# Two attention layers with an FP4 feed-forward block and routed experts

A Trainium2 kernel in raw Bass, and a series of changes to it. Each change is traced through the code, then its result is given.

The kernel runs in stages, each with its own `nc.Block()`: weight preparation, normalisation with the q, k and v projections, a feed-forward block on FP4-rounded activations, attention, a between stage with router, a second attention and the experts. `normalise_project` walks `CHUNKS` = 8 chunks of 512 tokens. In it the scalar engine and Pool split q and k into three bf16 parts, and the sync queue stores these in the DRAM tensors `q0` and `k0`. The part buffers alternate by chunk parity, and `parts[1]` lies in the memory of `sb["o"]`. Semaphores primed with `START` = 1 count the finished steps, and `load_operands` on the sync queue later brings the parts of one batch into `qp` and `kp`.

## The inputs

The reference program's inputs, by name, type and shape:

~~~text
L0_attn_query: float32 [4, 1024, 128]
L0_attn_key: float32 [4, 256, 128]
L0_attn_value: float32 [4, 256, 128]
L0_attn_in_proj_weight: float32 [384, 128]
L0_attn_out_proj_weight: float32 [128, 128]
L0_ffn_w_gate: float32 [352, 128]
L0_ffn_w_up: float32 [352, 128]
L0_ffn_w_down: float32 [128, 352]
L1_attn_Wq: float32 [128, 128]
L1_attn_Wk: float32 [128, 128]
L1_attn_Wv: float32 [128, 128]
L1_attn_Wo: float32 [128, 128]
L1_attn_bo: float32 [128]
L1_attn_Wconv: float32 [128, 128, 3]
L1_ffn_gate_w: float32 [128, 8]
L1_ffn_bias: float32 [8]
L1_ffn_up_w: float32 [8, 128, 512]
L1_ffn_up_b: float32 [8, 512]
L1_ffn_down_w: float32 [8, 512, 128]
L1_ffn_down_b: float32 [8, 128]
L1_ffn_sw_up: float32 [128, 512]
L1_ffn_sb_up: float32 [512]
L1_ffn_sw_down: float32 [512, 128]
L1_ffn_sb_down: float32 [128]
~~~

## The kernel

This version passes the check below. Parts that the changes do not touch are left out, as marked.

~~~python
from contextlib import ExitStack
import concourse.bass as bass
from concourse import mybir
ALU = mybir.AluOpType
ACT = mybir.ActivationFunctionType
F32 = mybir.dt.float32
BF16 = mybir.dt.bfloat16
I32 = mybir.dt.int32
U32 = mybir.dt.uint32
AX = mybir.AxisListType
P = 128
B, T, E = 4, 1024, 128
H, D = 16, 8
TILES = B * T // P
CHUNK = 512
CHUNKS = B * T // CHUNK
CT = CHUNK // P
INNER = 352
FPB = 16
STRIDE = 3
KEYS1 = 1 + (T - STRIDE) // STRIDE + 1
EXPERTS, HID = 8, 512
HT = HID // P
GH = 4
GROUPS = H // GH
PARTS = 3
PROWS = 6 * D
KROWS = 2 * PROWS
VW = 32
EPS = 1e-5
LOW0 = -1e30
LOW1 = -1e9
EXPONENT = 0x7F800000
MAGIC = 1.5 * 2.0 ** 22
START = 1
TUNING = [(8, 2800, 600, 1500, 1000), (10, 2800, 600, 2400, 1000)]
FIXED = 48
COUNTS = {
    "project": """
        xn_ready xq_steps xn_turned xnt_copied q_projected k_projected v_projected xq_turned xqt_copied
        qk_copied heads_done rests_done middles_done tails_done v_copied
        q_stored0 q_stored1 k_stored0 k_stored1""",
    "ffn": """
        operand_cleared x_staged gate_up_done silu_done hidden_steps hq_turned hqt_copied down_done y_added""",
    "attention": """
        scores_ready maxima_done split_steps maxima_turned maxima_copied maxima_stored scores_t_ready
        exp_done pv_done v_staged o_copied o_turned inverse_done o_done""",
    "between": """
        o_staged o_turned ot_copied projected x_added stats_done moment_steps root_steps xn_ready
        xn_turned xnt_copied xnt_saved q_projected q_copied split_steps q_stored logits_done conv_done
        conv_copied k_projected k_copied v_projected v_copied k_stored router_steps sigmoid_done
        conv_split""",
    "experts": """
        x_staged o_staged up_done gelu_done down_done expert_done o_turned ot_copied projected
        bias_steps part_added expert_added res_steps res_ready out_stored""",
}
COUNTS["attention0"] = COUNTS["attention1"] = COUNTS.pop("attention")
def prime(sp, semaphores):
    for semaphore in semaphores.values():
        sp.sem_inc(semaphore, START)
def wait_apart(eng, semaphore, value, passed):
    eng.wait_ge(semaphore, value)
    eng.sem_inc(passed, 1)
# ... lines 64 to 72 left out
def fp4_round(eng, x, v, m, scale, inverse, out, step, base, out_free=None):
# ... lines 74 to 84 left out
    eng.wait_ge(step, base + 5)
    if out_free is not None:
        eng.wait_ge(*out_free)
    return eng.tensor_tensor(out, v, scale.unsqueeze(2).broadcast_to(wide), ALU.mult)
def prepare_weights(nc, io, sb):
    with ExitStack() as ctx:
        def tmp(name, shape, dt=F32):
            return ctx.enter_context(nc.sbuf_tensor(name, shape, dt))
        def sem(name):
            return ctx.enter_context(nc.semaphore(name))
        NB = (6 * P + INNER) // FPB
# ... lines 96 to 101 left out
        gt = [ctx.enter_context(nc.psum_tensor(f"wt_psum{i}", [P, 512], F32)) for i in range(3)]
# ... lines 103 to 105 left out
        built, shaped, w_step, w_turned, w_copied = (
            sem("built"), sem("shaped"), sem("w_step"), sem("w_turned"), sem("w_copied"))
        operands_set = sem("operands_set")
        flat = wn[:, :, :].rearrange("p a b -> p (a b)")
        FULL = INNER // P * P
        REST = INNER - FULL
        block = ctx.enter_context(nc.Block())
        @block.sync
        def _(sp):
            for counts in sb["counts"].values():
                prime(sp, counts)
            x_view = io["x"].rearrange("b (g p) e -> p (b g) e", p=P)
            for b in range(B):
# ... lines 119 to 144 left out
        def _(pool):
# ... lines 146 to 163 left out
            for r in range(STRIDE):
                m = sb["mask_s1"][:, r, :]
                pool.affine_select(out=m, in_=m, compare_op=ALU.is_ge, fill=LOW1, base=r,
                                   pattern=[[-STRIDE, m.shape[1]]], channel_multiplier=1).then_inc(shaped, 1)
            m = sb["mask_t1"][:, :]
            pool.affine_select(out=m, in_=m, compare_op=ALU.is_ge, fill=LOW1, base=0,
                               pattern=[[1, m.shape[1]]], channel_multiplier=-STRIDE).then_inc(shaped, 1)
            for n in range(2):
                pool.memset(sb["vh"][n][:, :, :, D:D + 1], 1.0).then_inc(shaped, 1)
            pool.tensor_copy(sb["iota8"][:, :], sb["iota8i"][:, :]).then_inc(shaped, 1)
            pool.wait_ge(shaped, 4 + STRIDE + 1 + 2 + 1)
            for s in range(GROUPS):
                pool.memset(sb["kp"][s][KROWS:KROWS + PARTS, :, :], 1.0).then_inc(operands_set, 1)
                pool.wait_ge(operands_set, s + 1)
            pool.wait_ge(moment_steps, 6)
            pool.tensor_scalar(var[:, :], var[:, :], 1.0, EPS, ALU.mult, ALU.add).then_inc(root_steps, 1)
            pool.wait_ge(root_steps, 1)
            pool.tensor_tensor(sb["rstd"][:, :], var[:, :], sb["minus_half"][:, 0:TILES], ALU.pow).then_inc(root_steps, 1)
        @block.vector
        def _(dve):
            dve.memset(flat, 0.0).then_inc(w_zero, 1)
            for g in range(TILES):
                if g % (T // P) == 0:
                    dve.wait_ge(x_in[g // (T // P)], 16)
                dve.bn_stats(stats[:, g, :], sb["x"][:, g, :]).then_inc(stats_done, 1)
            dve.wait_ge(stats_done, TILES)
            moments(dve, stats, sb["mean"][:, :], var[:, :], mtmp[:, :], moment_steps, 0)
            dve.wait_ge(w_in, 16 * 7)
            fp4_scales(dve, wn[:, :, :], wam[:, :], wsc[:, :], winv[:, :], w_step, 0)
            fp4_round(dve, wn[:, :, :], wv[:, :, :], wm[:, :, :], wsc[:, :], winv[:, :], wn[:, :, :],
                      w_step, 4).then_inc(w_step, 1)
        @block.tensor
        def _(pe):
            pe.wait_ge(shaped, 2)
            pe.wait_ge(w_step, 10)
            for n in range(2):
                for t in range(3):
                    last = pe.transpose(gt[n][:, t * P:(t + 1) * P], flat[:, (3 * n + t) * P:(3 * n + t + 1) * P],
                                        sb["ident"][:, :])
                last.then_inc(w_turned, 1)
            for t in range(3):
                cols = min(P, INNER - t * P)
                last = pe.transpose(gt[2][0:cols, t * P:(t + 1) * P],
                                    flat[:, 6 * P + t * P:6 * P + t * P + cols], sb["ident"][:, :])
            last.then_inc(w_turned, 1)
        @block.scalar
        def _(act):
            act.wait_ge(w_turned, 1)
            act.activation(sb["wg"][:, :], gt[0][:, 0:INNER], ACT.Copy).then_inc(w_copied, 1)
            act.wait_ge(w_turned, 2)
            act.activation(sb["wu"][:, :], gt[1][:, 0:INNER], ACT.Copy).then_inc(w_copied, 1)
            act.wait_ge(w_turned, 3)
            act.activation(sb["wd"][:, 0:2, :], gt[2][:, 0:FULL].rearrange("p (t n) -> p t n", n=P),
                           ACT.Copy).then_inc(w_copied, 1)
            act.activation(sb["wd"][0:REST, 2, :], gt[2][0:REST, FULL:FULL + P], ACT.Copy).then_inc(w_copied, 1)
def moments(dve, stats, mean, var, tmp, step, base):
# ... lines 220 to 227 left out
    dve.scalar_tensor_tensor(var, var, 1.0 / (2 * n_half), tmp, ALU.mult, ALU.add).then_inc(step, 1)
def split_parts(pool, x, rest, parts, step, base, passed):
    pool.tensor_scalar(parts[:, 0, :], x, 1.0, 0.0, ALU.mult, ALU.add).then_inc(step, 1)
    pool.wait_ge(step, base + 1)
    pool.tensor_tensor(rest, x, parts[:, 0, :], ALU.subtract).then_inc(step, 1)
    wait_apart(pool, step, base + 2, passed)
    pool.tensor_scalar(parts[:, 1, :], rest, 1.0, 0.0, ALU.mult, ALU.add).then_inc(step, 1)
    pool.wait_ge(step, base + 3)
    pool.tensor_tensor(parts[:, 2, :], rest, parts[:, 1, :], ALU.subtract).then_inc(step, 1)
K_ROW_PARTS = (0, 0, 0, 1, 1, 2)
Q_ROW_PARTS = ((0, 3), (3, 2), (5, 1))
LOADS = 2 * (len(Q_ROW_PARTS) + 1)
Q_STORES, K_STORES = 16 * PARTS, 16 * len(K_ROW_PARTS)
def store_parts(sp, where, rows, parts, first, count, stored):
    for row, part in enumerate(rows):
        dst = where[:, row, :, :, bass.ds(first, count)].rearrange("g d a t -> g (d a) t")
        sp.dma_start(dst, parts[:, part, :]).then_inc(stored, 16)
def load_operands(sp, sb, dram, layer, keys, b, g):
    loaded = sb["loaded"][layer][g]
    for odd in range(2):
        r0 = PROWS * odd
        for product, n in Q_ROW_PARTS:
            src = dram[f"q{layer}"][2 * g + odd, 0:n, :, :, bass.ds(b * T, T)].rearrange("n d a t -> (n d) a t")
            sp.dma_start(sb["qp"][g][r0 + product * D:r0 + (product + n) * D, odd:GH:2, 0:T], src).then_inc(loaded, 16)
        src = dram[f"k{layer}"][2 * g + odd, :, :, :, bass.ds(b * keys, keys)].rearrange("n d a t -> (n d) a t")
        sp.dma_start(sb["kp"][g][r0:r0 + PROWS, :, 0:keys], src).then_inc(loaded, 16)
def normalise_project(nc, sb, dram):
    with ExitStack() as ctx:
        def tmp(name, shape, dt=F32):
            return ctx.enter_context(nc.sbuf_tensor(name, shape, dt))
        def bank(name):
            return ctx.enter_context(nc.psum_tensor(name, [P, 512], F32))
        NB = CHUNK // FPB
# ... lines 261 to 264 left out
        rest = [tmp(f"n_rest{i}", [P, CHUNK]) for i in range(2)]
        parts = [[tmp(f"n_parts{i}", [P, PARTS, CHUNK], BF16) for i in range(2)]]
        spare = sb["o"][:, :, :].rearrange("p a e -> p (a e)").bitcast(BF16)
        parts.append([spare[:, i * PARTS * CHUNK:(i + 1) * PARTS * CHUNK].rearrange("p (r t) -> p r t", r=PARTS)
                      for i in range(2)])
        p_xn, p_xq, p_v = bank("n_pxn"), bank("n_pxq"), bank("n_pv")
        p_qk = [bank("n_pq"), bank("n_pk")]
        s = sb["counts"]["project"]
        blocks = lambda a: a[:, :].rearrange("p (a b) -> p a b", b=FPB)
        X = sb["x"]
        block = ctx.enter_context(nc.Block())
        @block.vector
        def _(dve):
            with dve.Fori(0, CHUNKS) as n:
                dve.wait_ge(s["xn_turned"], START + n)
                for t in range(CT):
                    dve.tensor_scalar(xn[:, t * P:(t + 1) * P], X[:, bass.ds(n * CT + t, 1), :],
                                      sb["mean"][:, bass.ds(n * CT + t, 1)], sb["rstd"][:, bass.ds(n * CT + t, 1)],
                                      ALU.subtract, ALU.mult).then_inc(s["xn_ready"], 1)
                dve.wait_ge(s["xn_ready"], START + (n + 1) * CT)
                fp4_scales(dve, blocks(xn), am[:, :], sc[:, :], inv[:, :], s["xq_steps"], START + n * 10)
                fp4_round(dve, blocks(xn), blocks(xv), blocks(xm), sc[:, :], inv[:, :], blocks(xq),
                          s["xq_steps"], START + n * 10 + 4, (s["xq_turned"], START + n)).then_inc(s["xq_steps"], 1)
        @block.gpsimd
        def _(pool):
            with pool.Fori(0, CHUNKS // 2) as pair:
                for par in range(2):
                    n = 2 * pair + par
                    for i in range(2):
                        pool.wait_ge(s["qk_copied"], START + 2 * n + i + 1)
                        pool.wait_ge(s["heads_done"], START + 2 * n + i + 1)
                        pool.wait_ge(s["tails_done"], START + 2 * n)
                        pool.tensor_tensor(rest[i][:, :], qk[i][:, :], parts[par][i][:, 0, :], ALU.subtract)\
                            .then_inc(s["rests_done"], 1)
                    for i in range(2):
                        pool.wait_ge(s["rests_done"], START + 2 * n + i + 1)
                        pool.wait_ge(s["middles_done"], START + 2 * n + i + 1)
                        pool.tensor_tensor(parts[par][i][:, 2, :], rest[i][:, :], parts[par][i][:, 1, :], ALU.subtract)\
                            .then_inc(s["tails_done"], 1)
        @block.sync
        def _(sp):
            with sp.Fori(0, CHUNKS // 2) as pair:
                for par in range(2):
                    n = 2 * pair + par
                    for i, (where, rows, stored) in enumerate((("q0", range(PARTS), "q_stored"),
                                                               ("k0", K_ROW_PARTS, "k_stored"))):
                        sp.wait_ge(s["middles_done"], START + 2 * n + i + 1)
                        sp.wait_ge(s["tails_done"], START + 2 * n + i + 1)
                        store_parts(sp, dram[where], rows, parts[par][i], n * CHUNK, CHUNK,
                                    s[f"{stored}{par}"])
            sp.wait_ge(s["q_stored0"], START + Q_STORES * CHUNKS // 2)
            sp.wait_ge(s["k_stored0"], START + K_STORES * CHUNKS // 2)
        @block.tensor
        def _(pe):
            def turn_xn(n):
                pe.wait_ge(s["xn_ready"], START + (n + 1) * CT)
                pe.wait_ge(s["xnt_copied"], START + n)
                for t in range(CT):
                    last = pe.transpose(p_xn[:, t * P:(t + 1) * P], xn[:, t * P:(t + 1) * P], sb["ident"][:, :])
                last.then_inc(s["xn_turned"], 1)
            def turn_xq(n):
                pe.wait_ge(s["xq_steps"], START + (n + 1) * 10)
                pe.wait_ge(s["xqt_copied"], START + n)
                for t in range(CT):
                    last = pe.transpose(p_xq[:, t * P:(t + 1) * P], xq[:, t * P:(t + 1) * P], sb["ident"][:, :])
                last.then_inc(s["xq_turned"], 1)
            def project(n):
                pe.wait_ge(s["xnt_copied"], START + n + 1)
                for i, done in enumerate(("q_projected", "k_projected")):
                    pe.wait_ge(s["heads_done"], START + 2 * n)
                    pe.matmul(p_qk[i][:, :], sb["wqkv"][:, i * E:(i + 1) * E], xnt[:, :],
                              start=True, stop=True).then_inc(s[done], 1)
                pe.wait_ge(s["v_copied"], START + n)
                for t in range(CT):
                    last = pe.matmul(p_v[:, t * P:(t + 1) * P], xnt[:, t * P:(t + 1) * P],
                                     sb["wqkv"][:, 2 * E:3 * E], start=True, stop=True)
                last.then_inc(s["v_projected"], 1)
            turn_xn(0)
            project(0)
            with pe.Fori(1, CHUNKS) as n:
                turn_xn(n)
                turn_xq(n - 1)
                project(n)
            turn_xq(CHUNKS - 1)
        @block.scalar
        def _(act):
            def copy_xn(n):
                act.wait_ge(s["xn_turned"], START + n + 1)
                act.wait_ge(s["v_projected"], START + n)
                act.activation(xnt[:, :], p_xn[:, :], ACT.Copy).then_inc(s["xnt_copied"], 1)
            def copy_xq(n):
                act.wait_ge(s["xq_turned"], START + n + 1)
                act.activation(sb["big"][:, bass.ds(n * CHUNK, CHUNK)], p_xq[:, :], ACT.Copy)\
                    .then_inc(s["xqt_copied"], 1)
            def project(pair, par):
                n = 2 * pair + par
                for i, (done, stored, count, scale) in enumerate((("q_projected", "q_stored", Q_STORES, D ** -0.5),
                                                                  ("k_projected", "k_stored", K_STORES, 1.0))):
                    act.wait_ge(s[done], START + n + 1)
                    act.wait_ge(s["rests_done"], START + 2 * n)
                    act.activation(qk[i][:, :], p_qk[i][:, :], ACT.Copy, scale=scale).then_inc(s["qk_copied"], 1)
                    act.wait_ge(s[f"{stored}{par}"], START + count * pair)
                    act.activation(parts[par][i][:, 0, :], p_qk[i][:, :], ACT.Copy, scale=scale)\
                        .then_inc(s["heads_done"], 1)
                act.wait_ge(s["v_projected"], START + n + 1)
                act.activation(sb["v0"][:, bass.ds(n * CT, CT), :],
                               p_v[:, :].rearrange("p (t f) -> p t f", f=P), ACT.Copy).then_inc(s["v_copied"], 1)
                for i in range(2):
                    act.wait_ge(s["rests_done"], START + 2 * n + i + 1)
                    act.activation(parts[par][i][:, 1, :], rest[i][:, :], ACT.Copy).then_inc(s["middles_done"], 1)
            copy_xn(0)
            project(0, 0)
            copy_xn(1)
            copy_xq(0)
            project(0, 1)
            with act.Fori(1, CHUNKS // 2) as pair:
                for par in range(2):
                    n = 2 * pair + par
                    copy_xn(n)
                    copy_xq(n - 1)
                    project(pair, par)
            copy_xq(CHUNKS - 1)
def quantised_ffn(nc, sb, dram):
    with ExitStack() as ctx:
        def tmp(name, shape, dt=F32):
            return ctx.enter_context(nc.sbuf_tensor(name, shape, dt))
        def bank(name):
            return ctx.enter_context(nc.psum_tensor(name, [P, 512], F32))
        NB = INNER // FPB
        REST = INNER % P
        PAIRS = TILES // 2
        xs = tmp("f_xs", [P, 2 * P])
        act_gate = tmp("f_silu", [P, 2 * INNER])
        h, hv, hm, hq = (tmp(n, [P, 2 * NB, FPB]) for n in ("f_h", "f_v", "f_m", "f_hq"))
        am, sc, inv = (tmp(n, [P, 2 * NB]) for n in ("f_am", "f_sc", "f_inv"))
        hqt = tmp("f_hqt", [P, 2, 3, P])
        p_gate = [bank(f"f_pg{i}") for i in range(2)]
        p_up = [bank(f"f_pu{i}") for i in range(2)]
        p_turn = [bank(f"f_pt{i}") for i in range(2)]
        p_down = bank("f_pd")
        s = sb["counts"]["ffn"]
        HS = 2 + 4 + 6
        flat = lambda a: a[:, :, :].rearrange("p a b -> p (a b)")
        block = ctx.enter_context(nc.Block())
        @block.sync
        def _(sp):
            sp.wait_ge(sb["counts"]["project"]["q_stored1"], START + Q_STORES * CHUNKS // 2)
            sp.wait_ge(sb["counts"]["project"]["k_stored1"], START + K_STORES * CHUNKS // 2)
            sp.wait_ge(sb["later_in"], 16 * sb["later_loads"])
            for g in range(GROUPS):
                sp.wait_ge(s["operand_cleared"], START + g + 1)
                load_operands(sp, sb, dram, 0, T, 0, g)
        @block.gpsimd
        def _(pool):
            def stage(i):
                pool.wait_ge(s["gate_up_done"], START + 2 * i)
                pool.tensor_copy(xs[:, :], sb["big"][:, bass.ds(i * 2 * P, 2 * P)]).then_inc(s["x_staged"], 1)
            for g in range(GROUPS):
                stage(g)
                pool.memset(sb["qp"][g][0:KROWS, :, :], 0.0).then_inc(s["operand_cleared"], 1)
            with pool.Fori(GROUPS, PAIRS) as i:
                stage(i)
        @block.tensor
        def _(pe):
            def gate_up(i, first=False):
                pe.wait_ge(s["x_staged"], START + i + 1)
                for u in range(2):
                    if not first:
                        pe.wait_ge(s["silu_done"], START + 2 * (i - 1) + u + 1)
                        pe.wait_ge(s["hidden_steps"], START + HS * (i - 1) + u + 1)
# ... lines 435 to 465 left out
        def _(act):
            def silu(i, first=False):
                for u in range(2):
                    act.wait_ge(s["gate_up_done"], START + 2 * i + u + 1)
                    if not first:
                        act.wait_ge(s["hidden_steps"], START + HS * (i - 1) + u + 1)
                    act.activation(act_gate[:, u * INNER:(u + 1) * INNER], p_gate[u][:, 0:INNER], ACT.Silu)\
                        .then_inc(s["silu_done"], 1)
            def copy(i):
                act.wait_ge(s["down_done"], START + i)
                for u in range(2):
                    act.wait_ge(s["hq_turned"], START + 2 * i + u + 1)
                    act.activation(hqt[:, u, 0:2, :], p_turn[u][:, 0:2 * P].rearrange("p (k n) -> p k n", n=P),
                                   ACT.Copy).then_inc(s["hqt_copied"], 1)
                    act.activation(hqt[0:REST, u, 2, :], p_turn[u][0:REST, 2 * P:3 * P], ACT.Copy)\
                        .then_inc(s["hqt_copied"], 1)
            silu(0, first=True)
            silu(1)
            with act.Fori(1, PAIRS - 1) as i:
                copy(i - 1)
                silu(i + 1)
            copy(PAIRS - 2)
            copy(PAIRS - 1)
        @block.vector
        def _(dve):
            step = s["hidden_steps"]
            def add(i):
                dve.wait_ge(s["down_done"], START + i + 1)
                xt = sb["x"][:, bass.ds(2 * i, 2), :]
                dve.tensor_tensor(xt, xt, p_down[:, 0:2 * P].rearrange("p (a e) -> p a e", e=E), ALU.add)\
                    .then_inc(s["y_added"], 1)
            def hidden(i, with_add=True):
                base = START + HS * i
                for u in range(2):
                    dve.wait_ge(s["silu_done"], START + 2 * i + u + 1)
                    dve.tensor_tensor(flat(h)[:, u * INNER:(u + 1) * INNER], act_gate[:, u * INNER:(u + 1) * INNER],
                                      p_up[u][:, 0:INNER], ALU.mult).then_inc(step, 1)
                dve.wait_ge(step, base + 2)
                fp4_scales(dve, h[:, :, :], am[:, :], sc[:, :], inv[:, :], step, base + 2)
                if with_add:
                    add(i - 2)
                fp4_round(dve, h[:, :, :], hv[:, :, :], hm[:, :, :], sc[:, :], inv[:, :], hq[:, :, :],
                          step, base + 6, (s["hq_turned"], START + 2 * i)).then_inc(step, 1)
            hidden(0, with_add=False)
            hidden(1, with_add=False)
            with dve.Fori(2, PAIRS) as i:
                hidden(i)
            add(PAIRS - 2)
            add(PAIRS - 1)
class Geometry:
# ... lines 516 to 547 left out
    def pair_cost(self, st):
        return 2 * (CHUNK - st["off"] + FIXED + (st["mask"][1] + FIXED if st["mask"] else 0))
    def halves(self, st):
        return [(st["off"], CHUNK)] if st["off"] >= CHUNK // 2 else [(st["off"], CHUNK // 2), (CHUNK // 2, CHUNK)]
    def batch_schedule(self, first, last):
# ... lines 553 to 561 left out
        def weigh(before, half):
# ... lines 563 to 565 left out
            if half < len(halves):
                put(4 * (halves[half][1] - halves[half][0] + FIXED), "weigh", g, n, half)
                if st["last"] and half == len(halves) - 1:
                    put(0, "end", g, st["c"], 0)
                    out.append((now + self.out_time, ("turn_out", g, st["c"], 0)))
                    out.append((now + self.out_time + self.scale_time, ("scale_out", g, st["c"], 0)))
        before = None
        for g in range(GROUPS):
            starts.append(now)
            for n, st in enumerate(self.steps):
                for pair in range(2):
                    put(self.pair_cost(st), "pair", g, n, pair)
                    if before:
                        weigh(before, pair)
                before = (g, n)
            put(0, "next_load", g, 0, 0)
# ... lines 582 to 586 left out
        for g in range(1, GROUPS if last else GROUPS + 2):
            for k in range(self.F):
                if (g == 1 and k < self.lead) or (g == GROUPS + 1 and k >= self.lead):
                    continue
                at = starts[g - 1] + length * (sum(cost[:k]) - sum(cost[:self.lead])) / sum(cost)
# ... lines 592 to 597 left out
def attention(nc, sb, dram, layer):
    geo = Geometry(layer)
    F, S = geo.F, geo.S
# ... lines 601 to 603 left out
    with ExitStack() as ctx:
        def tmp(name, shape, dt=F32):
            return ctx.enter_context(nc.sbuf_tensor(f"a{layer}_{name}", shape, dt))
        def sem(name):
            return ctx.enter_context(nc.semaphore(f"a{layer}_{name}"))
        RING = 3
# ... lines 610 to 617 left out
        p_s = [ctx.enter_context(nc.psum_tensor(f"a{layer}_ps{i}", [P, 512], F32)) for i in range(2)]
        p_st = [ctx.enter_context(nc.psum_tensor(f"a{layer}_pst{i}", [P, 2, 512], F32)) for i in range(2)]
        p_o = ctx.enter_context(nc.psum_tensor(f"a{layer}_po", [P, 512], F32))
        p_turn = ctx.enter_context(nc.psum_tensor(f"a{layer}_pt", [P, 512], F32))
        s = sb["counts"][f"attention{layer}"]
        block = ctx.enter_context(nc.Block())
        def batches(eng, body):
# ... lines 625 to 628 left out
        def _(sp):
            def run(b, schedule, last):
                for what, g, k, part in schedule:
                    n = b * GROUPS + g
                    if what == "copy_max":
                        sp.wait_ge(s["maxima_copied"], START + n + 1)
                        sp.dma_start(sb["qp"][g % GROUPS][KROWS:KROWS + PARTS, :, :].rearrange("r j t -> r (j t)"),
                                     top_rows[:, :]).then_inc(s["maxima_stored"], 16)
                    if what == "next_load" and not last:
                        sp.wait_ge(s["scores_t_ready"], START + 2 * S * (n + 1))
                        load_operands(sp, sb, dram, layer, geo.keys, b + 1, g)
            run(0, geo.batch_schedule(True, False), True)
            batches(sp, run)
        @block.gpsimd
        def _(pool):
            def stage(b, g):
                n = b * GROUPS + g
                kt, full = geo.key_tiles, geo.keys // P
                f0 = g % GROUPS * GH * D
                v0 = (b if isinstance(g, int) and g < GROUPS else b + 1) * kt
                dst = sb["vh"][g % 2]
                last = pool.tensor_copy(dst[:, 0:full, :, 0:D],
# ... lines 651 to 661 left out
            def run(b, schedule, last):
                for g in range(GROUPS):
                    if last and g >= GROUPS - 2:
                        continue
                    pool.wait_ge(s["pv_done"], START + S * (b * GROUPS + g + 1))
                    stage(b, g + 2)
            batches(pool, run)
        VS = 1 if geo.keys % P == 0 else 2
        @block.tensor
        def _(pe):
            def fill(b, g, k):
                f, slot = geo.fills[k], g % GROUPS
                at = (b * GROUPS + g) * F + k
                if k == 0:
                    pe.wait_ge(sb["loaded"][layer][slot], 16 * LOADS * (b + g // GROUPS + 1))
                if not (isinstance(b, int) and g == 0 and k < 2):
                    pe.wait_ge(s["maxima_done"], START + at - 1)
                bank, w, nh = p_s[(g * F + k) % 2], f["width"], len(f["heads"])
# ... lines 680 to 685 left out
                for i, j in enumerate(f["heads"]):
                    last = pe.matmul(bank[:, i * room:i * room + w],
                                     sb["qp"][slot][0:KROWS, j, f["qt"] * P:(f["qt"] + 1) * P],
                                     sb["kp"][slot][0:KROWS, j // 2, f["k0"]:f["k0"] + w],
                                     start=not f["mask"], stop=True, skip_group_check=True)
                last.then_inc(s["scores_ready"], 1)
            def pair(b, g, k, half, local):
                st, slot = geo.steps[k], g
                n = b * GROUPS + g
                if k == 0 and half == 0:
                    pe.wait_ge(s["maxima_stored"], START + 16 * (n + 1))
                pe.wait_ge(s["exp_done"], START + 2 * (b * GROUPS * S + local) + half - (1 if local or half else 0))
# ... lines 698 to 704 left out
                for i in range(2):
                    last = pe.matmul(p_st[half][0:st["rows"], i, off:CHUNK],
                                     sb["kp"][slot][0:KROWS + PARTS, half, st["kt"] * P:st["kt"] * P + st["rows"]],
                                     sb["qp"][slot][0:KROWS + PARTS, 2 * half + i,
                                                    st["c"] * CHUNK + off:(st["c"] + 1) * CHUNK],
# ... lines 710 to 767 left out
        def _(act):
            def run(b, schedule, last):
                for what, g, k, part in schedule:
                    n = b * GROUPS + g
                    if what == "copy_max":
                        act.wait_ge(s["maxima_turned"], START + n + 1)
                        act.wait_ge(s["maxima_stored"], START + 16 * n)
                        act.activation(top_rows[:, :], p_turn[0:top_rows.shape[0], 0:P // 2].bitcast(BF16), ACT.Copy)\
                            .then_inc(s["maxima_copied"], 1)
                    if what == "pair":
                        st, local = geo.steps[k], g * S + k
                        if part == 0:
                            act.wait_ge(s["pv_done"], START + b * GROUPS * S + max(0, local - RING + 1))
                        act.wait_ge(s["scores_t_ready"], START + 2 * (b * GROUPS * S + local) + part + 1)
                        act.activation(probs[local % RING][0:st["rows"], 2 * part:2 * part + 2, st["off"]:CHUNK],
                                       p_st[part][0:st["rows"], :, st["off"]:CHUNK], ACT.Exp)\
                            .then_inc(s["exp_done"], 1)
                    if what == "end":
                        act.wait_ge(s["pv_done"], START + S * n + 1 + max(
                            i for i, st in enumerate(geo.steps) if st["c"] == k))
                        act.wait_ge(s["o_turned"], START + 2 * n + k)
                        act.activation(o_raw[:, :], p_o[:, :], ACT.Copy).then_inc(s["o_copied"], 1)
            run(0, geo.batch_schedule(True, False), True)
            batches(act, run)
# ... lines 792 to 840 left out
def between_layers(nc, sb, dram):
    BT = T // P
    KT = -(-KEYS1 // P)
    with ExitStack() as ctx:
        def tmp(name, shape, dt=F32):
            return ctx.enter_context(nc.sbuf_tensor("b_" + name, shape, dt))
        def bank(name):
            return ctx.enter_context(nc.psum_tensor("b_" + name, [P, 512], F32))
# ... lines 849 to 862 left out
        RS = 1 + 2 * BT + 9
        X = sb["x"]
# ... lines 865 to 876 left out
        def _(pool):
            pool.memset(sb["wexp"][:, :, EXPERTS:EXPERTS + 1], 1.0)
            def root(n):
                wait_apart(pool, s["moment_steps"], START + 6 * (n + 1), sb["passed"])
                pool.tensor_scalar(var[:, :], var[:, :], 1.0, EPS, ALU.mult, ALU.add).then_inc(s["root_steps"], 1)
                pool.wait_ge(s["root_steps"], START + 2 * n + 1)
                pool.tensor_tensor(rstd[:, :], var[:, :], sb["minus_half"][:, 0:CT], ALU.pow)\
                    .then_inc(s["root_steps"], 1)
            def chunk(following, n, b, c, more=False):
                if following is not None:
                    root(following)
                pool.wait_ge(s["q_copied"], START + n + 1)
                wait_apart(pool, s["q_stored"], START + Q_STORES * (2 * b), sb["passed"])
                split_parts(pool, qf[:, :], rest[:, :], q_parts[c][:, :, :], s["split_steps"], START + 4 * n,
                            sb["passed"])
                pool.wait_ge(s["split_steps"], START + 4 * n + 4)
            def batch(b):
                pool.wait_ge(s["k_copied"], START + b + 1)
                wait_apart(pool, s["k_stored"], START + K_STORES * b, sb["passed"])
                split_parts(pool, kf[:, :], rest[:, 0:KEYS1], k_parts[:, :, :], s["conv_split"], START + 4 * b,
                            sb["passed"])
                pool.wait_ge(s["conv_split"], START + 4 * b + 4)
            root(0)
            run(pool, chunk, batch)
        @block.sync
        def _(sp):
            def store(b):
                for c in range(2):
                    n = 2 * b + c
                    sp.wait_ge(s["split_steps"], START + 4 * (n + 1))
                    store_parts(sp, dram["q1"], range(PARTS), q_parts[c], b * T + c * CHUNK, CHUNK, s["q_stored"])
                sp.wait_ge(s["conv_split"], START + 4 * (b + 1))
                store_parts(sp, dram["k1"], K_ROW_PARTS, k_parts, b * KEYS1, KEYS1, s["k_stored"])
            store(0)
            sp.wait_ge(s["q_stored"], START + Q_STORES * 2)
            sp.wait_ge(s["k_stored"], START + K_STORES)
            for g in range(GROUPS):
                load_operands(sp, sb, dram, 1, KEYS1, 0, g)
            with sp.Fori(1, B) as b:
                store(b)
            sp.wait_ge(s["q_stored"], START + Q_STORES * CHUNKS)
            sp.wait_ge(s["k_stored"], START + K_STORES * B)
        @block.tensor
        def _(pe):
            def turn_o(n):
# ... lines 922 to 925 left out
                last.then_inc(s["o_turned"], 1)
            def project(n):
                pe.wait_ge(s["ot_copied"], START + n + 1)
                pe.wait_ge(s["x_added"], START + n)
                for t in range(CT):
                    last = pe.matmul(p_y[:, t * P:(t + 1) * P], o_t[:, t * P:(t + 1) * P], sb["wout"][:, :],
                                     start=True, stop=True)
                last.then_inc(s["projected"], 1)
# ... lines 934 to 953 left out
            def batch(b):
# ... lines 955 to 961 left out
                pe.matmul(p_k[:, 0:KEYS1], sb["wk1"][:, :], kct[:, :], start=True, stop=True)\
                    .then_inc(s["k_projected"], 1)
                pe.wait_ge(s["v_copied"], START + 2 * b)
                for t in range(KT):
                    rows = min(P, KEYS1 - t * P)
# ... lines 967 to 973 left out
        def _(act):
# ... lines 975 to 990 left out
            def batch(b):
# ... lines 992 to 1000 left out
                act.activation(sb["v1"][:, bass.ds(b * KT, full), :],
                               p_v[:, 0:full * P].rearrange("p (t f) -> p t f", f=P), ACT.Copy)\
                    .then_inc(s["v_copied"], 1)
                rows = KEYS1 - full * P
                act.activation(sb["v1"][0:rows, bass.ds(b * KT + full, 1), :],
                               p_v[0:rows, full * P:(full + 1) * P].rearrange("p (t f) -> p t f", f=P), ACT.Copy)\
                    .then_inc(s["v_copied"], 1)
                act.wait_ge(s["router_steps"], START + RS * b + 1)
                act.activation(sig[:, :, :], logit[:, :, :], ACT.Sigmoid).then_inc(s["sigmoid_done"], 1)
# ... lines 1010 to 1012 left out
        def _(dve):
# ... lines 1014 to 1050 left out
            def batch(b):
# ... lines 1052 to 1060 left out
                for t in range(BT):
                    dve.max_index(where[:, t, :], top[:, t, :], sig[:, t, :]).then_inc(step, 1)
                at = base + 1 + 2 * BT
                dve.wait_ge(step, START + at)
                dve.tensor_copy(where_f[:, :, :], where[:, :, 0:2]).then_inc(step, 1)
                dve.tensor_tensor(den[:, :], top[:, :, 0], top[:, :, 1], ALU.add).then_inc(step, 1)
                dve.wait_ge(step, START + at + 2)
# ... lines 1068 to 1085 left out
def experts(nc, sb, out):
    ALL = EXPERTS + 1
    UPS = ALL * HT
    with ExitStack() as ctx:
        def tmp(name, shape, dt=F32):
            return ctx.enter_context(nc.sbuf_tensor("e_" + name, shape, dt))
        def bank(name):
            return ctx.enter_context(nc.psum_tensor("e_" + name, [P, 512], F32))
        UR, HR, BEHIND = 3, 4, 2
# ... lines 1095 to 1103 left out
        RES = 4 + 2
        X = sb["x"]
# ... lines 1106 to 1108 left out
        def _(pool):
            def stage_x(n, par):
                pool.tensor_copy(xc[par][:, :], sb["big"][:, bass.ds(n * CHUNK, CHUNK)]).then_inc(s["x_staged"], 1)
            def stage_o(n):
                pool.wait_ge(s["o_turned"], START + n)
                pool.tensor_copy(o_st[:, :].rearrange("p (t e) -> p t e", e=E),
                                 sb["o"][:, bass.ds(n * CT, CT), :]).then_inc(s["o_staged"], 1)
            for n in range(2):
                stage_x(n, n)
                stage_o(n)
            with pool.Fori(1, CHUNKS // 2) as i:
                for par in range(2):
                    pool.wait_ge(s["up_done"], START + UPS * (2 * i + par - 1))
                    stage_x(2 * i + par, par)
                    stage_o(2 * i + par)
        @block.tensor
        def _(pe):
            def chunk(n, par):
                for k in range(UPS + BEHIND):
                    if k < UPS:
# ... lines 1129 to 1163 left out
        def _(act):
            with act.Fori(0, CHUNKS) as n:
                for k in range(UPS):
                    act.wait_ge(s["up_done"], START + UPS * n + k + 1)
                    act.wait_ge(s["down_done"], START + UPS * n + max(0, k - HR + 1))
                    act.activation(hidden[k % HR][:, :], p_up[k % UR][:, :], ACT.Gelu,
                                   bias=sb["upb"][:, k // HT, k % HT:k % HT + 1]).then_inc(s["gelu_done"], 1)
                    if k == HT + 1:
                        act.wait_ge(s["o_turned"], START + n + 1)
                        act.wait_ge(s["projected"], START + n)
                        act.activation(o_t[:, :], p_t[:, :], ACT.Copy).then_inc(s["ot_copied"], 1)
# ... lines 1175 to 1177 left out
                def weight(t, e):
                    return sb["wexp"][:, bass.ds(n * CT + t, 1), e:e + 1].rearrange("p a e -> p (a e)")
# ... lines 1180 to 1217 left out
        def _(sp):
            with sp.Fori(0, CHUNKS) as n:
                sp.wait_ge(s["res_ready"], START + CT * (n + 1))
                sp.dma_start(out_view[:, bass.ds(n * CT, CT), :], res[:, :, :]).then_inc(s["out_stored"], 16)
            sp.wait_ge(s["out_stored"], START + 16 * CHUNKS)
def build(nc, io, out):
    with ExitStack() as ctx:
        sb = {}
        def keep(name, shape, dt=F32):
            sb[name] = ctx.enter_context(nc.sbuf_tensor(name, shape, dt))
# ... lines 1228 to 1232 left out
        sb["qp"] = [ctx.enter_context(nc.sbuf_tensor(f"qp{i}", [KROWS + PARTS, GH, T], BF16)) for i in range(GROUPS)]
        sb["kp"] = [ctx.enter_context(nc.sbuf_tensor(f"kp{i}", [KROWS + PARTS, GH // 2, T], BF16)) for i in range(GROUPS)]
        sb["vh"] = [ctx.enter_context(nc.sbuf_tensor(f"vh{i}", [P, T // P, GH, VW], F32)) for i in range(2)]
# ... lines 1236 to 1254 left out
        sb["counts"] = {stage: {n: ctx.enter_context(nc.semaphore(f"{stage}_{n}")) for n in names.split()}
                        for stage, names in COUNTS.items()}
        sb["loaded"] = [[ctx.enter_context(nc.semaphore(f"loaded{layer}_{g}")) for g in range(GROUPS)]
                        for layer in range(2)]
        sb["passed"] = ctx.enter_context(nc.semaphore("passed"))
        sb["later_in"] = ctx.enter_context(nc.semaphore("later_in"))
        sb["experts_in"] = ctx.enter_context(nc.semaphore("experts_in"))
        dram = {f"{name}{layer}": nc.dram_tensor(f"{name}{layer}_parts", [2 * GROUPS, rows, D, 2, B * n], BF16,
# ... lines 1263 to 1272 left out
def kernel(**inputs):
# ... lines 1274 to 1296 left out
    io = {k: nc.dram_tensor("in_" + k, v.shape, mybir.dt.from_np(v.dtype), kind="ExternalInput").ap()
          for k, v in arrays.items()}
    out = nc.dram_tensor("out", (B, T, E), F32, kind="ExternalOutput").ap()
# ... lines 1300 to 1303 left out
~~~

## The check

Each version is built for the chip and then run in the instruction-level simulator with its race detector on. The run must end, and the outputs must be finite and agree with the reference within bounds. A version can fail by a data race (a PSUM bank conflict among them), a semaphore race, a deadlock, NaN or inf, wrong values, a read of memory that it has not written, or a refusal by the build. The simulator fills memory that was never written with NaN and refuses most reads of bytes that still belong to an earlier tile.

## Change 1, to the kernel above

~~~diff
--- before.py
+++ after.py
@@ -312,8 +312,9 @@
                         sp.wait_ge(s["tails_done"], START + 2 * n + i + 1)
                         store_parts(sp, dram[where], rows, parts[par][i], n * CHUNK, CHUNK,
                                     s[f"{stored}{par}"])
-            sp.wait_ge(s["q_stored0"], START + Q_STORES * CHUNKS // 2)
-            sp.wait_ge(s["k_stored0"], START + K_STORES * CHUNKS // 2)
+            for par in range(2):
+                sp.wait_ge(s[f"q_stored{par}"], START + Q_STORES * CHUNKS // 2)
+                sp.wait_ge(s[f"k_stored{par}"], START + K_STORES * CHUNKS // 2)
         @block.tensor
         def _(pe):
             def turn_xn(n):
@@ -408,8 +409,6 @@
         block = ctx.enter_context(nc.Block())
         @block.sync
         def _(sp):
-            sp.wait_ge(sb["counts"]["project"]["q_stored1"], START + Q_STORES * CHUNKS // 2)
-            sp.wait_ge(sb["counts"]["project"]["k_stored1"], START + K_STORES * CHUNKS // 2)
             sp.wait_ge(sb["later_in"], 16 * sb["later_loads"])
             for g in range(GROUPS):
                 sp.wait_ge(s["operand_cleared"], START + g + 1)
~~~

The waits on `q_stored1` and `k_stored1` move from the head of the sync queue in `quantised_ffn` to the end of the one in `normalise_project`, beside those on `q_stored0` and `k_stored0`. Two things are to be checked: whether every `load_operands` call for layer 0 follows the landing of both parities' stores, and whether all four semaphores reach their awaited totals within `normalise_project`.

Loads for layer 0 are issued by `sp`, in the `for g in range(GROUPS)` loop of `quantised_ffn` and in the `next_load` branch of `attention`. The four waits now stand on that same queue ahead of both, behind the `sp.Fori(0, CHUNKS // 2)` loop that issues every store. The Trainium skill's page "DMA: Bandwidth & Descriptors" states that a semaphore wait happens on the issuing sequencer before a DMA is dispatched. No load leaves before all four totals are met.

Each parity has `CHUNKS // 2` = 4 chunks. `store_parts` issues 3 DMAs of 16 per chunk for q and 6 for k. The semaphores climb from 1 to 1 + 4 × 48 = 193 and 1 + 4 × 96 = 385, exactly the awaited values, so each total needs every store of its parity.

The store loop waits only for `middles_done` and `tails_done`. The scalar engine asks for `START + count * pair` with `pair` at most 3, which is 145 and 289, supplied by stores of earlier trips. No store needs anything behind the new waits, so all four totals are reached.

Verdict: it passes the check.

Result: the version passed the check.

## Change 2, on top of change 1

~~~diff
--- before.py
+++ after.py
@@ -38,8 +38,7 @@
 COUNTS = {
     "project": """
         xn_ready xq_steps xn_turned xnt_copied q_projected k_projected v_projected xq_turned xqt_copied
-        qk_copied heads_done rests_done middles_done tails_done v_copied
-        q_stored0 q_stored1 k_stored0 k_stored1""",
+        qk_copied heads_done rests_done middles_done tails_done v_copied q_stored k_stored""",
     "ffn": """
         operand_cleared x_staged gate_up_done silu_done hidden_steps hq_turned hqt_copied down_done y_added""",
     "attention": """
@@ -310,11 +309,9 @@
                                                                ("k0", K_ROW_PARTS, "k_stored"))):
                         sp.wait_ge(s["middles_done"], START + 2 * n + i + 1)
                         sp.wait_ge(s["tails_done"], START + 2 * n + i + 1)
-                        store_parts(sp, dram[where], rows, parts[par][i], n * CHUNK, CHUNK,
-                                    s[f"{stored}{par}"])
-            for par in range(2):
-                sp.wait_ge(s[f"q_stored{par}"], START + Q_STORES * CHUNKS // 2)
-                sp.wait_ge(s[f"k_stored{par}"], START + K_STORES * CHUNKS // 2)
+                        store_parts(sp, dram[where], rows, parts[par][i], n * CHUNK, CHUNK, s[stored])
+            sp.wait_ge(s["q_stored"], START + Q_STORES * CHUNKS)
+            sp.wait_ge(s["k_stored"], START + K_STORES * CHUNKS)
         @block.tensor
         def _(pe):
             def turn_xn(n):
@@ -357,14 +354,14 @@
                 act.wait_ge(s["xq_turned"], START + n + 1)
                 act.activation(sb["big"][:, bass.ds(n * CHUNK, CHUNK)], p_xq[:, :], ACT.Copy)\
                     .then_inc(s["xqt_copied"], 1)
-            def project(pair, par):
-                n = 2 * pair + par
+            def project(n, par):
                 for i, (done, stored, count, scale) in enumerate((("q_projected", "q_stored", Q_STORES, D ** -0.5),
                                                                   ("k_projected", "k_stored", K_STORES, 1.0))):
                     act.wait_ge(s[done], START + n + 1)
                     act.wait_ge(s["rests_done"], START + 2 * n)
                     act.activation(qk[i][:, :], p_qk[i][:, :], ACT.Copy, scale=scale).then_inc(s["qk_copied"], 1)
-                    act.wait_ge(s[f"{stored}{par}"], START + count * pair)
+                    if not (isinstance(n, int) and n == 0):
+                        act.wait_ge(s[stored], START + count * (n - 1))
                     act.activation(parts[par][i][:, 0, :], p_qk[i][:, :], ACT.Copy, scale=scale)\
                         .then_inc(s["heads_done"], 1)
                 act.wait_ge(s["v_projected"], START + n + 1)
@@ -377,13 +374,13 @@
             project(0, 0)
             copy_xn(1)
             copy_xq(0)
-            project(0, 1)
+            project(1, 1)
             with act.Fori(1, CHUNKS // 2) as pair:
                 for par in range(2):
                     n = 2 * pair + par
                     copy_xn(n)
                     copy_xq(n - 1)
-                    project(pair, par)
+                    project(n, par)
             copy_xq(CHUNKS - 1)
 def quantised_ffn(nc, sb, dram):
     with ExitStack() as ctx:
~~~

One `q_stored` and one `k_stored` replace the per-parity semaphores, and the scalar engine's `project` waits on them for a count of `n - 1` chunks. Two things are to be checked: whether `START + count * (n - 1)` proves that chunk `n - 2`'s stores have finished reading `parts[par][i]`, and whether the final sync waits cover every store before `load_operands` reads.

At n = 2 the scalar engine overwrites `parts[0][0][:, 0, :]`, which chunk 0's first q store reads. Its guard is `act.wait_ge(s[stored], START + count * (n - 1))`, which is 1 + 48 = 49. Chunk 0's three q stores add 48 to `q_stored`, and chunk 1's three stores add another 48 to the same semaphore.

The sync loop issues chunk 1's q stores once `middles_done` and `tails_done` reach `START + 3`; it does not wait for chunk 0's stores. The scalar engine has already issued chunk 1's middles in `project(1, 1)`. All six DMAs can be in flight. Increments of chunk 0's and chunk 1's stores together can make 1 + 48 = 49 while chunk 0's first store still reads its part. The Trainium skill's DMA page warns of this for two DMAs in flight on one semaphore.

The final sync waits ask for 1 + 48 × 8 = 385 and 1 + 96 × 8 = 769, the full totals, so the loads are covered. The wait at n = 2 proves nothing about chunk 0: a semaphore race, harmful on a chip too.

Verdict: it fails with a semaphore race.

Result: the version failed with a semaphore race.

~~~text
SemaphoreRace: Activation (I-759) waits for semaphore $115 project_q_stored >= 49, which can be met by SP (I-532) (incremented it to 17), SP (I-537) (incremented it to 33), SP (I-542) (incremented it to 49) and also by SP (I-577) (incremented it to 65), SP (I-582) (incremented it to 81), SP (I-587) (incremented it to 97): on hardware the wait may pass after either.
~~~

## Change 3, to the kernel above

~~~diff
--- before.py
+++ after.py
@@ -179,6 +179,8 @@
             pool.tensor_scalar(var[:, :], var[:, :], 1.0, EPS, ALU.mult, ALU.add).then_inc(root_steps, 1)
             pool.wait_ge(root_steps, 1)
             pool.tensor_tensor(sb["rstd"][:, :], var[:, :], sb["minus_half"][:, 0:TILES], ALU.pow).then_inc(root_steps, 1)
+            for s in range(GROUPS):
+                pool.memset(sb["qp"][s][0:KROWS, :, :], 0.0).then_inc(operands_set, 1)
         @block.vector
         def _(dve):
             dve.memset(flat, 0.0).then_inc(w_zero, 1)
~~~

The Pool queue of `prepare_weights` gains a memset to zero of rows `0:KROWS` of each `qp` buffer, each one incrementing `operands_set`. Two things are to be checked: whether these writes are ordered against every other access of those `qp` rows, including the memsets in `quantised_ffn`, and whether every wait on `operands_set` keeps its meaning with the four extra increments.

The new memsets write rows 0 to `KROWS` - 1 = 95 of each `qp` buffer, partitions that belong to Q7 cores 0 to 5. `quantised_ffn` clears the same rows with `pool.memset(sb["qp"][g][0:KROWS, :, :], 0.0)`, later on the same Pool queue. By the Trainium skill's GPSIMD page, each core starts the next instruction when its share of the previous one is finished, so Pool's waits on `rests_done` in `normalise_project`, which later Pool instructions raise, show the new memsets finished before the second write.

The later memset increments `operand_cleared`. `sp` waits for `START + g + 1` before `load_operands` overwrites rows of that buffer, and the PE's `fill` waits on `sb["loaded"]` before it reads them. The `copy_max` DMA writes rows 96 to 98, which are disjoint. The new zeros are ordered and overwritten.

The waits on `operands_set` in the `kp` loop ask for 1, 2, 3 and 4. They stand ahead of the new memsets on the Pool queue, so 4 is reached by the `kp` memsets alone before a new one can start. The additions carry the count from 4 to 8, and no wait for up to 4 can be met by them.

Verdict: it passes the check.

Result: the version passed the check.

## Change 4, to the kernel above

~~~diff
--- before.py
+++ after.py
@@ -408,8 +408,6 @@
         block = ctx.enter_context(nc.Block())
         @block.sync
         def _(sp):
-            sp.wait_ge(sb["counts"]["project"]["q_stored1"], START + Q_STORES * CHUNKS // 2)
-            sp.wait_ge(sb["counts"]["project"]["k_stored1"], START + K_STORES * CHUNKS // 2)
             sp.wait_ge(sb["later_in"], 16 * sb["later_loads"])
             for g in range(GROUPS):
                 sp.wait_ge(s["operand_cleared"], START + g + 1)
~~~

The waits on `q_stored1` and `k_stored1` at the head of the sync queue in `quantised_ffn` are removed, and nothing is added elsewhere. Two things are to be checked: whether the odd chunks' stores into `q0` and `k0` are known to have landed before `load_operands` reads them, and whether `sb["o"]`, which holds `parts[1]`, is rewritten only after those stores have read it.

Stores of odd chunks raise `q_stored1` by 48 and `k_stored1` by 96 per chunk, from 1 to 193 and 385 over chunks 1, 3, 5 and 7. In `project(3, 1)` the scalar engine waits for `START + count * pair`, which is 145 and 289. `sp` in turn waits for chunk 7's `middles_done`, which follows those waits. Chunks 1, 3 and 5 have therefore landed before `quantised_ffn` loads batch 0, which is chunks 0 and 1.

Chunk 7 is different. Its three q stores carry `q_stored1` from 145 to 193, and its six k stores carry `k_stored1` from 289 to 385. The two deleted lines asked for 193 and 385; the printed waits that remain on these two semaphores end at 145 and 289. The `next_load` for batch 3 reads chunk 7 behind a wait on `scores_t_ready`, which no store raises. Standing later on the `sp` queue does not prove that an earlier DMA has landed.

`parts[1]` in `sb["o"]` is read by these same nine stores. The program ends with no engine ordered after chunk 7's increments: a semaphore race.

Verdict: it fails with a semaphore race.

Result: the version failed with a semaphore race.

~~~text
SemaphoreRace: The program ends on core 0 but no engine of the core is ordered after these semaphore increments. Wait for each on core 0 before the program ends (a plain Pool drain also waits for Pool's own DMAs):
  semaphore $116 project_q_stored1: SP (I-579) (incremented it to 161), SP (I-584) (incremented it to 177), SP (I-589) (incremented it to 193)
  semaphore $118 project_k_stored1: SP (I-594) (incremented it to 305), SP (I-595) (incremented it to 321), SP (I-596) (incremented it to 337), 2 more, and last SP (I-611) (incremented it to 385)
~~~
